# A change to a kernel

A Trainium2 kernel in raw Bass. Each change is traced through the code before it is run; then its result is given, and at the end why.

## The inputs

The reference program's inputs, by name, type and shape:

~~~text
x: float32 [16, 128, 256]
ctx_1024: float32 [16, 128, 256]
mask_BxS2_ff1: float32 [16, 128]
L0_xattn_Wq: float32 [256, 256]
L0_xattn_bq: float32 [256]
L0_xattn_Wk: float32 [256, 256]
L0_xattn_bk: float32 [256]
L0_xattn_Wv: float32 [256, 256]
L0_xattn_bv: float32 [256]
L0_xattn_Wo: float32 [256, 256]
L0_xattn_bo: float32 [256]
L0_ffn_Wr: float32 [256, 8]
L0_ffn_rb: float32 [8]
L0_ffn_W1: float32 [8, 256, 512]
L0_ffn_W2: float32 [8, 512, 256]
L0_ffn_W3: float32 [8, 256, 512]
L0_ffn_Ws1: float32 [256, 512]
L0_ffn_Ws2: float32 [512, 256]
L0_ffn_Ws3: float32 [256, 512]
L1_xattn_Wq: float32 [256, 256]
L1_xattn_bq: float32 [256]
L1_xattn_Wk: float32 [256, 256]
L1_xattn_bk: float32 [256]
L1_xattn_Wv: float32 [256, 256]
L1_xattn_bv: float32 [256]
L1_xattn_Wo: float32 [256, 256]
L1_xattn_bo: float32 [256]
L1_ffn_router_weight: float32 [16, 256]
L1_ffn_e_bias: float32 [16]
L1_ffn_gate_w: float32 [16, 128, 256]
L1_ffn_up_w: float32 [16, 128, 256]
L1_ffn_down_w: float32 [16, 256, 128]
L1_ffn_sh_gate_w: float32 [256, 256]
L1_ffn_sh_up_w: float32 [256, 256]
L1_ffn_sh_down_w: float32 [256, 256]
~~~

## The kernel

This version passes the check below. Parts that the changes do not touch are left out, as marked.

~~~python
from contextlib import ExitStack
import numpy as np
import concourse.bass as bass
from concourse import mybir
B, S, D = 16, 128, 256
HEADS, HD = 16, 16
P = 128
KT = D // P
BLK = 4
NBLK = B // BLK
TOK = B * S
N = BLK * S
GRP = 4
NG = HEADS // GRP
# ... lines 15 to 21 left out
TILE = 256
TILES = (TOK * TOP0 + E0 * (TILE - 1)) // TILE
# ... lines 24 to 26 left out
def program(nc, x, ctxT, maskrow, tab_in, ident_in, aw, ab, arow, rw, rrow, fw, sort_in, empty_in, sorted_x, summed, out):
# ... lines 28 to 32 left out
    ctx = ExitStack()
    with ctx:
        def sb(stack, name, shape, dt):
            return stack.enter_context(nc.sbuf_tensor(name, shape, dt))
        def sem(name):
            return ctx.enter_context(nc.semaphore(name))
# ... lines 39 to 44 left out
        ident = sb(ctx, "ident", [P, P], F32)
        stats = sb(ctx, "stats", [P, 2, BLK, 6], F32)
        meanvar = sb(ctx, "meanvar", [P, NBLK, BLK, 2], F32)
        std = sb(ctx, "std", [P, NBLK, BLK], F32)
        rstd = sb(ctx, "rstd", [P, NBLK, BLK], F32)
# ... lines 50 to 55 stand in the diff
        half_col = sb(ctx, "half_col", [P, 2], F32)
        quarter_col = sb(ctx, "quarter_col", [P, 2], F32)
        q_bias = sb(ctx, "q_bias", [P, 2], F32)
        pick_col = sb(ctx, "pick_col", [P, GRP], F32)
        first_col = sb(ctx, "first_col", [P, 1], F32)
# ... lines 61 to 63 left out
        bv_row = [sb(ctx, f"bv_row{l}", [P, D], F32) for l in range(2)]
        bo_row = [sb(ctx, f"bo_row{l}", [P, D], F32) for l in range(2)]
        NE, TOPS = [E0, E1], [TOP0, TOP1]
# ... lines 67 to 79 left out
        ctx_raw = sb(at, "ctx_raw", [P, KT, N], F32)
        ctx_hi = sb(at, "ctx_hi", [P, KT, N], F32R)
        ctx_lo = sb(at, "ctx_lo", [P, KT, N], F32R)
        aw_hi = sb(at, "aw_hi", [P, 3, KT, D], F32R)
        aw_out = sb(at, "aw_out", [P, KT, D], F32)
        aw_lo = sb(at, "aw_lo", [P, 3, KT, D], F32R)
# ... lines 86 to 106 left out
        aw_raw = sb(at, "aw_raw", [P, 2, KT * D], F32)
# ... lines 108 to 142 left out
        ft.close()
        bank = [ctx.enter_context(nc.psum_tensor(f"bank{i}", [P, 512], F32)) for i in range(8)]
        s_in = sem("s_in")
        s_ident = sem("s_ident")
        s_first = sem("s_first")
        s_x = [sem(f"s_x{n}") for n in range(NBLK)]
        s_store = sem("s_store")
        s_set = sem("s_set")
        s_mask = sem("s_mask")
        s_vset = sem("s_vset")
        s_cols = sem("s_cols")
        s_picks = sem("s_picks")
        s_wsplit = [sem(f"s_route_split{l}") for l in range(2)]
# ... lines 156 to 162 stand in the diff
              for l in range(2)]
        FF = [stage_sems(["w_in0", "w_in1", "w_hi", "w_lo", "up", "act", "hid", "hhi", "hlo", "y", "acc",
                          "route"], l) for l in range(2)]
        RT = {n: sem(n) for n in ("rprod", "rT", "rturn", "rcopy", "rfun_in", "rfun")}
        TS = stage_sems(["const_in", "const", "pick", "rank", "idx", "scatter", "tlabel", "w_in0", "w_in1",
                         "w_in2", "w_in3", "w_hi", "w_lo",
                         "x_in0", "x_in1", "xT", "xhi", "xlo", "up", "act", "hid", "hhi", "hlo", "down", "ycopy",
                         "y_out0", "y_out1", "add"], "tile")
# ... lines 171 to 201 stand in the diff
            return it * STEPS + ls
# ... lines 203 to 215 stand in the diff
        @block.sync
        def _(sp):
# ... lines 218 to 231 stand in the diff
            def later_constants():
                sp.dma_start(mask_col[:], maskrow.rearrange("o (b t) -> (o t) b", t=S),
                             allow_slow_non_contiguous=True).then_inc(s_in, 16)
                sp.dma_start(bo_row[0][:], arow[0][1:2, :].to_broadcast([P, D])).then_inc(s_in, 16)
                sp.dma_start(bias_col[1][:], ab[1]).then_inc(s_in, 16)
                sp.dma_start(bv_row[1][:], arow[1][0:1, :].to_broadcast([P, D])).then_inc(s_in, 16)
                sp.dma_start(bo_row[1][:], arow[1][1:2, :].to_broadcast([P, D])).then_inc(s_in, 16)
                for l in range(2):
                    sp.dma_start(route_w[l][:], rw[l]).then_inc(s_in, 16)
                    sp.dma_start(route_b[l][:], rrow[l].to_broadcast([P, NE[l]])).then_inc(s_in, 16)
            for l in range(2):
                a, f, J = AT[l], FF[l], JT[l]
                if l > 0:
                    sp.wait_ge(TS["w_lo"], 2 * TILES - 2)
                    sp.dma_start(ctx_raw[:], ctxT[:, :, 0:N]).then_inc(a["ctx_in"], 16)
                    sp.wait_ge(TS["ycopy"], TILES)
                for i, w in enumerate(W_ORDER[l]):
# ... lines 249 to 255 stand in the diff
                    for q in range(2):
                        sp.wait_ge(TS[f"y_out{q}"], 32 * ((TILES + 1 - q) // 2))
                    for n in range(NBLK):
                        src = summed[1 + N * n:1 + N * (n + 1), :].rearrange("(b s) d -> s b d", s=S)
# ... lines 260 to 262 left out
                for n in range(NBLK - 1):
                    sp.wait_ge(a["ctx_lo"], n + 1)
                    sp.dma_start(ctx_raw[:], ctxT[:, :, n * N + N:n * N + 2 * N]).then_inc(a["ctx_in"], 16)
                if l == 0:
# ... lines 267 to 273 left out
                    src = empty_row[:, 0, 0:D].unsqueeze(1).to_broadcast([P, (TOK + TILE) // P, D])
# ... lines 275 to 277 left out
                for par in range(2):
# ... lines 279 to 285 stand in the diff
                        if isinstance(it, int) and it == 0:
# ... lines 287 to 289 left out
                        rows = sorted_x[ds(j * TILE, TILE), :] if not isinstance(it, int) else \
                            sorted_x[j * TILE:(j + 1) * TILE, :]
                        sp.dma_start(xs[:, q], rows.rearrange("(c p) d -> p c d", p=P)).then_inc(TS[f"x_in{q}"], 16)
# ... lines 293 to 314 left out
        def _(pool):
            def add_bias(m, n, bo, a):
                pool.wait_ge(LN["ln_xn"], 4 * (NBLK * m + n) + 4)
                rows = xres[:, BLK * n:BLK * (n + 1), :]
                nc.gpsimd.tensor_tensor(rows, rows, bo[:].unsqueeze(1).to_broadcast([P, BLK, D]),
                                        ALU.add).then_inc(a["xbo"], 1)
# ... lines 321 to 328 left out
            def context_low(a, m):
                pool.wait_ge(a["ctx_hi"], m + 1)
                nc.gpsimd.tensor_tensor(ctx_lo[:], ctx_raw[:], ctx_hi[:].bitcast(F32),
                                        ALU.subtract).then_inc(a["ctx_lo"], 1)
# ... lines 333 to 384 left out
            nc.gpsimd.memset(eps_col[:], EPS).then_inc(s_set, 1)
            nc.gpsimd.memset(zero_col[:], 0.0).then_inc(s_set, 1)
            pool.wait_ge(s_set, 2)
            def split_routers():
              for l in range(2):
                nc.gpsimd.tensor_copy(route_wr[l][:, :, 0, :], route_w[l][:]).then_inc(s_wsplit[l], 1)
                pool.wait_ge(s_wsplit[l], 1)
                nc.gpsimd.tensor_tensor(route_wr[l][:, :, 1, :], route_w[l][:],
                                        route_wr[l][:, :, 0, :].bitcast(F32), ALU.subtract).then_inc(s_wsplit[l], 1)
# ... lines 394 to 400 stand in the diff
                        nc.gpsimd.tensor_tensor(k_full[:, m % 2, r, :], qk[:, r, :], rope_b[:, r, :],
                                                ALU.subtract).then_inc(a["kk"], 1)
                    else:
                        nc.gpsimd.tensor_tensor(qk[:, r, :], qk[:, r, :], rope_b[:, r, :],
                                                ALU.subtract).then_inc(a["rot"], 1)
                def three_parts(b):
                    pool.wait_ge(a["max"], NG * (b + 1))
# ... lines 408 to 414 left out
                    nc.gpsimd.tensor_tensor(rest, full, hi, ALU.subtract).then_inc(a["low3"], 1)
# ... lines 416 to 418 left out
                    nc.gpsimd.tensor_tensor(lo, rest, mid, ALU.subtract).then_inc(a["low3"], 1)
# ... lines 420 to 422 left out
                nc.gpsimd.memset(v_full[:, :, :, :, HD], 1.0).then_inc(a["vset"], 1)
# ... lines 424 to 447 stand in the diff
                        pool.wait_ge(a["turn"], 12)
# ... lines 449 to 459 left out
        def _(act):
            def deviation(m, n):
# ... lines 462 to 475 stand in the diff
            def router_copy(l, n):
                rows = slice(0, 2 * NE[l])
# ... lines 478 to 537 left out
            for l in range(2):
                a, f, J = AT[l], FF[l], JT[l]
                def weights_high(steps):
                    for i in steps:
                        act.wait_ge(a[f"aw_in{i % 2}"], 16 * (i // 2 + 1))
                        nc.scalar.activation(aw_hi[:, W_ORDER[l][i]].rearrange("p k d -> p (k d)"), aw_raw[:, i % 2, :],
                                             ACT.Copy).then_inc(a["aw_hi"], 1)
                def context_high(m):
                    act.wait_ge(a["ctx_in"], m * 16 + 16)
                    if m:
# ... lines 548 to 554 stand in the diff
                            for h in range(2):
                                nc.scalar.activation(q_half[:, m % 2, u % 2, h, :], qk[:, u % 2, :], ACT.Copy,
                                                     scale=half_col[:, h:h + 1]).then_inc(a[f"q{u % 2}set"], 1)
# ... lines 558 to 579 left out
                def output_turned_copy(b):
                    act.wait_ge(a["oT"], b + 1)
# ... lines 582 to 600 stand in the diff
                            exponential(b, 0)
# ... lines 602 to 604 left out
                        if b < B:
                            exponential(b, 2)
# ... lines 607 to 619 stand in the diff
                        if b == 14:
                            deviation(2 * l + 1, 2)
                        if b == B:
# ... lines 623 to 651 stand in the diff
                    normal(2, 1)
                    for item in (Q0, Q1):
                        unit_out(0, item)
                    high(2, 1)
# ... lines 656 to 701 left out
        def _(dve):
# ... lines 703 to 708 left out
            def scales(m, n):
                dve.wait_ge(LN["ln_std"], (NBLK * m + n) + 1)
                nc.vector.reciprocal(rstd[:, n, :], std[:, n, :]).then_inc(LN["ln_rstd"], 1)
# ... lines 712 to 719 stand in the diff
                                            xT_hi[:, k, cols].bitcast(F32), ALU.subtract).then_inc(LN["ln_lo"], 1)
            def route(l, f):
                E, K = NE[l], TOPS[l]
                W = E + 8 - K
                done = [0]
                def link(ins):
                    done[0] += 1
                    ins.then_inc(f["route"], 1)
                    dve.wait_ge(f["route"], done[0])
# ... lines 729 to 740 left out
                else:
# ... lines 742 to 746 left out
                    best, pair = r1[0][:], r1[1][:]
# ... lines 748 to 863 left out
            def tiles_back(n):
                dve.wait_ge(s_x[n], 32)
                rows = xres[:, BLK * n:BLK * (n + 1), :]
                nc.vector.tensor_tensor(rows, xn_all[:, BLK * n:BLK * (n + 1), 0:D], rows, ALU.add).then_inc(TS["add"], 1)
                dve.wait_ge(TS["add"], n + 1)
            def acc(f, it, ls, subs, first):
                par, n = divmod(ls, NBLK)
                for sub in subs:
# ... lines 872 to 874 left out
                    rows = xres[:, BLK * n + sub, :]
# ... lines 876 to 904 left out
            def picks():
                dve.wait_ge(s_ident, 16)
                nc.vector.tensor_reduce(half_col[:], ident[:].rearrange("p (r j d) -> p j r d", r=NG, j=2), AX.XY,
                                        ALU.add).then_inc(s_cols, 1)
                strips = ident[:].rearrange("p (r c) -> p r c", r=NG)
                nc.vector.tensor_reduce(pick_col[:], strips[:, :, 0:3 * GRP].rearrange("p r (k h) -> p h r k", k=3), AX.XY,
                                        ALU.add).then_inc(s_cols, 1)
                nc.vector.tensor_reduce(first_col[:], strips[:, :, 0], AX.X, ALU.add).then_inc(s_cols, 1)
                dve.wait_ge(s_cols, 3)
                nc.vector.tensor_scalar(quarter_col[:], half_col[:], 0.25, None, ALU.mult).then_inc(s_cols, 1)
                nc.vector.tensor_copy(first_row[:], first_col[:].to_broadcast([P, P])).then_inc(s_cols, 1)
                dve.wait_ge(s_cols, 5)
            def pick_rows():
                nc.vector.tensor_copy(ident_bf[:], ident[:]).then_inc(s_picks, 1)
                nc.vector.tensor_copy(pick[:], pick_col[:].unsqueeze(2).to_broadcast([P, GRP, P])).then_inc(s_picks, 1)
            for l in range(2):
                a, f, J = AT[l], FF[l], JT[l]
# ... lines 922 to 933 stand in the diff
                    dve.wait_ge(a["proj"], u + 1)
# ... lines 935 to 954 left out
                def values(m, item):
                    h = (V0, V1).index(item)
                    if m == 0:
                        dve.wait_ge(a["vset"], 2)
                    dve.wait_ge(a["vps"], 2 * m + h + 1)
                    src = bank[unit_bank(l, m, item)]
                    for c in range(2):
                        nc.vector.tensor_tensor(v_full[:, m % 2, 2 * h + c, :, 0:HD],
                                                src[:, D * c:D * (c + 1)].rearrange("p (h d) -> p h d", h=HEADS),
                                                bv_row[l][:].rearrange("p (h d) -> p h d", h=HEADS),
                                                ALU.add).then_inc(a["v"], 1)
# ... lines 966 to 973 stand in the diff
                    for r in range(NG):
                        dve.wait_ge(a["score"], b + 1)
                        nc.vector.tensor_reduce(low_f[:, b % 2, r, :],
                                                bank[r][:].rearrange("p (h t) -> p h t", h=GRP), AX.X, ALU.max,
                                                negate=True).then_inc(a["max"], 1)
# ... lines 979 to 990 left out
                def next_statistics(n):
                    dve.wait_ge(a["xadd"], BLK * (n + 1))
# ... lines 993 to 1000 stand in the diff
                            scales(2 * l + 1, 0)
# ... lines 1002 to 1060 stand in the diff
                    tiles_back(1)
# ... lines 1062 to 1067 stand in the diff
                    tiles_back(3)
# ... lines 1069 to 1077 stand in the diff
                scales(2 * l + 1, NBLK - 1)
                low(2 * l + 1, NBLK - 1)
# ... lines 1080 to 1111 left out
        def _(pe):
            def rows_turned(m, n, k):
                pe.wait_ge(LN["ln_xn"], 4 * (NBLK * m + n) + 4)
                for t in range(BLK):
                    src = xn_all[:, BLK * n + t, 0:D] if m % 2 else xn[:, n % 2, t, :]
                    last = nc.tensor.transpose(bank[ln_bank(m, n, k)][:, P * t:P * (t + 1)],
                                               src[:, P * k:P * (k + 1)], ident[:])
                last.then_inc(LN["ln_T"], 1)
# ... lines 1120 to 1141 left out
            def down(f, J, it, ls, first):
# ... lines 1143 to 1146 left out
                for sub in range(BLK):
                    rows = slice(P * sub, P * (sub + 1))
# ... lines 1149 to 1214 left out
            def experts(l, f, J, it, first, final):
                for ls in range(STEPS):
                    if ls + 1 < STEPS:
                        up(l, f, J, it, ls + 1, first)
                    elif not final:
                        up(l, f, J, it + 1, 0, False)
                    down(f, J, it, ls, first)
# ... lines 1222 to 1228 stand in the diff
                    if item in (K0, K1):
                        pe.wait_ge(a["ctx_lo"], m + 1)
                        right = (lambda k: ctx_hi[:, k, :], lambda k: ctx_lo[:, k, :])
                    else:
                        pe.wait_ge(LN["ln_lo"], 2 * (NBLK * 2 * l + m + 1))
                        cols = slice(N * m, N * (m + 1))
                        right = (lambda k: xT_hi[:, k, cols], lambda k: xT_lo[:, k, cols])
                    products(bank[unit_bank(l, m, item)][:], (wt(aw_hi), wt(aw_lo)), right).then_inc(a["proj"], 1)
                def values(m, item):
                    pe.wait_ge(a["ctx_lo"], m + 1)
                    h = (V0, V1).index(item)
                    for c in range(2):
                        rows = slice(P * (2 * h + c), P * (2 * h + c + 1))
                        last = products(bank[unit_bank(l, m, item)][:, D * c:D * (c + 1)],
                                        (lambda k: ctx_hi[:, k, rows], lambda k: ctx_lo[:, k, rows]),
                                        (lambda k: aw_hi[:, V_W, k, :], lambda k: aw_lo[:, V_W, k, :]))
                    last.then_inc(a["vps"], 1)
                def make_item(m, item):
                    if item in (X0, X1):
                        rows_turned(2 * l, m, (X0, X1).index(item))
                    elif item in (V0, V1):
                        values(m, item)
                    else:
                        unit(m, item)
                def scores(b):
# ... lines 1254 to 1263 left out
                    for u in range(KT):
                        for h in range(2):
                            for r in range(NG):
                                rows = slice(32 * r, 32 * r + 32)
# ... lines 1268 to 1271 left out
                    if l == 1:
                        for r in range(NG):
                            rows = slice(32 * r, 32 * r + 32)
# ... lines 1275 to 1278 left out
                def scores_turned(b):
                    n, c = divmod(b, BLK)
                    if b >= 1:
                        pe.wait_ge(a["exp"], NG * b)
                    if b >= 2:
# ... lines 1284 to 1292 stand in the diff
                            rows = slice(32 * r, 32 * r + 32)
                            nc.tensor.matmul(bank[4 + r][:, 256 * u:256 * u + 256], k_full[rows, n % 2, u, cols],
                                             q_half[rows, n % 2, u, :, cols], start=(u == 0), stop=False)
                    pe.wait_ge(a["lowcopy"], b + 1)
                    for h in range(GRP):
                        for r in range(NG):
                            rows = slice(32 * r, 32 * r + 32)
# ... lines 1300 to 1302 left out
                def banks_read(m, item):
                    if item in (X0, X1):
                        pe.wait_ge(LN["ln_lo"], 2 * (NBLK * 2 * l + m) + (X0, X1).index(item) + 1)
# ... lines 1306 to 1316 stand in the diff
                                     stop=True).then_inc(a["lowT"], 1)
                def weighed(b):
                    n, c = divmod(b, BLK)
                    pe.wait_ge(a["exp"], NG * (b + 1))
# ... lines 1321 to 1350 left out
                def projected(b):
# ... lines 1352 to 1354 left out
                    else:
                        pe.wait_ge(a["exp"], NG * B)
                    if b >= 1:
                        pe.wait_ge(a["xadd"], b)
                    if b == 0:
                        pe.wait_ge(a["aw_in2"], 16)
                    for k in range(KT):
                        last = nc.tensor.matmul(bank[6][:, 0:D], oT[:, b % 2, k, :], aw_out[:, k, :],
                                                start=(k == 0), stop=(k == KT - 1))
# ... lines 1364 to 1379 stand in the diff
                        if made and b + 1 < B:
                            lows_turned(b + 1)
                        if 1 <= b <= B:
                            turned_back(b - 1)
                        if not made and b + 1 < B:
# ... lines 1385 to 1393 stand in the diff
                        if 1 <= b <= B:
# ... lines 1395 to 1410 left out
                def router_turn(n):
                    pe.wait_ge(RT["rT"], NBLK * l + n + 1)
                    for t in range(BLK):
                        at_col = 2 * E * (BLK * n + t)
                        last = nc.tensor.transpose(bank[7][:, at_col:at_col + 2 * E],
# ... lines 1416 to 1468 stand in the diff
                pe.wait_ge(a["xadd"], B)
# ... lines 1470 to 1502 left out
def kernel(**inputs):
# ... lines 1504 to 1514 left out
    arrays["ctxT"] = tiles(a["ctx_1024"].reshape(TOK, D).T)
# ... lines 1516 to 1534 left out
    rows = [np.arange(E0) * TILE, (np.arange(E0)[None, :] < np.arange(E0)[:, None]).reshape(-1), np.arange(TILES)]
# ... lines 1536 to 1544 left out
    def unit(linear, gated, out):
        return np.concatenate([flat(linear), flat(gated), flat(out)], axis=1)
# ... lines 1547 to 1561 left out
    sorted_x = nc.dram_tensor("sorted_x", (TILES * TILE, XW), _mybir.dt.float32, kind="Internal").ap()
# ... lines 1563 to 1568 left out
~~~

## The check

Each version is built for the chip and then run in the instruction-level simulator with its race detector on. The run must end, and the outputs must be finite and agree with the reference within bounds. A version can fail by a data race, a semaphore race, a deadlock, NaN or inf, wrong values, a read of memory that it has not written, or a refusal by the build. The simulator fills memory that was never written with NaN and refuses most reads of bytes that still belong to an earlier tile.

## Change 1, to the kernel above

~~~diff
--- before.py
+++ after.py
@@ -50,6 +50,7 @@
         shift = sb(ctx, "shift", [P, NBLK, BLK], F32)
         eps_col = sb(ctx, "eps_col", [P, 1], F32)
         zero_col = sb(ctx, "zero_col", [P, 1], F32)
+        spare_col = sb(ctx, "spare_col", [P, 1], F32)
         rope_tab = sb(ctx, "rope_tab", [P, 2, 2, S], F32)
         empty_row = sb(ctx, "empty_row", [P, 2, XW], F32)
         first_row = sb(ctx, "first_row", [P, P], BF16)
@@ -156,7 +157,7 @@
         def stage_sems(names, l):
             return {n: sem(f"{n}_{l}") for n in names}
         LN = {n: sem(n) for n in ("ln_stat", "ln_var", "ln_std", "ln_rstd", "ln_xn", "ln_T", "ln_hi", "ln_lo")}
-        AT = [stage_sems(["aw_in0", "aw_in1", "aw_in2", "aw_hi", "aw_lo", "ctx_in", "ctx_hi", "ctx_lo",
+        AT = [stage_sems(["aw_in0", "aw_in1", "aw_in2", "aw_hi", "aw_lo", "aw_lov", "ctx_in", "ctx_hi", "ctx_lo",
                           "proj", "rope", "rot", "q0set", "q1set", "kk", "vps", "vset", "v",
                           "score", "max", "low3", "lowT", "lowset", "lowcopy", "turn", "exp", "pv", "ocopy", "oback", "rden", "o",
                           "oT", "ocopied", "wo", "xadd", "xbo"], l)
@@ -171,31 +172,36 @@
         def ln_bank(m, n, k):
             if m % 2:
                 return ((4, 5), (2, 3), (4, 5), (6, 5))[n][k]
-            if m == n == 0:
-                return k
-            return (6 if (m, n) in ((0, 2), (2, 0), (2, 1)) else 4) + k
+            if n < 2:
+                return ((0, 2), (6, 6))[m // 2][n] + k
+            return slot_bank(m // 2, n, (X0, X1)[k])
         NSORT = P + E0 + E0 * E0 + TILES + 1
         PAIRS = TILES // 2
-        NW = 3
         JT = [2, 1]
         Q_W, K_W, V_W = range(3)
         W_FROM = [[0, 2, 4], [0, 1, 2]]
         OUT_FROM = [5, 3]
         W_ORDER = [[K_W, Q_W, V_W], [K_W, V_W, Q_W]]
-        KV_WEIGHTS = 2
         PAIR = [r ^ 1 for r in range(32)]
         K0, K1, Q0, Q1, V0, V1, X0, X1 = "k0", "k1", "q0", "q1", "v0", "v1", "x0", "x1"
-        def build_at(l, b):
-            if b < 3:
-                return (1,) + ((K0, K1), (Q0, Q1), (V0, V1))[b]
-            m, s = (b + 1) // BLK + 1, (b + 1) % BLK
-            if l == 0:
-                if b == 6:
-                    return 3, X0, X1
-                return (m,) + ((K0, V0), (K1, V1), (Q0, Q1))[s] if m < NBLK and s < 3 else None
-            return (m,) + ((X0, X1), (K0, K1), (Q0, Q1), (V0, V1))[s] if m < NBLK else None
-        def unit_no(m, item):
-            return 4 * m + (K0, K1, Q0, Q1).index(item)
+        PLAN = [{0: ((1, K0), (1, K1)), 1: ((1, Q0), (1, Q1)), 2: ((1, V0), (1, V1)),
+                 3: ((2, K0), (2, X0)), 4: ((2, K1), (2, X1)), 5: ((2, Q0), (2, Q1)), 6: ((2, V0), (2, V1)),
+                 7: ((3, K0), (3, X0)), 8: ((3, K1), (3, X1)), 9: ((3, Q0), (3, Q1)), 10: ((3, V0),), 11: ((3, V1),)},
+                {0: ((1, Q0),), 1: ((1, Q1),), 2: ((2, X0), (2, X1)),
+                 3: ((2, K0),), 4: ((2, K1),), 5: ((2, Q0), (2, Q1)), 6: ((2, V0), (2, V1)),
+                 7: ((3, K0), (3, X0)), 8: ((3, K1), (3, X1)), 9: ((3, Q0), (3, Q1)), 10: ((3, V0),), 11: ((3, V1),)}]
+        AHEAD = [((0, K0), (0, K1), (0, Q0), (0, Q1)),
+                 ((0, K0), (0, K1), (1, K0), (1, K1), (0, Q0), (0, Q1))]
+        def items_of(l, b):
+            return PLAN[l].get(b, ())
+        UNIT_ORDER = [[p for p in AHEAD[l] + tuple(q for b in sorted(PLAN[l]) for q in PLAN[l][b])
+                       if p[1] in (K0, K1, Q0, Q1)] for l in range(2)]
+        def unit_no(l, m, item):
+            return UNIT_ORDER[l].index((m, item))
+        def slot_bank(l, m, item):
+            for pair in PLAN[l].values():
+                if (m, item) in pair:
+                    return 4 + pair.index((m, item))
         HALF = UNITS // 2
         STEPS = 2 * NBLK
         def step_no(it, ls):
@@ -203,13 +209,11 @@
         def tile_no(it, ls, j, J):
             return it * (STEPS * J) + (ls * J + j)
         def unit_bank(l, m, item):
-            if m == 0 and l == 0:
-                return {K0: 4, K1: 5, Q0: 6, Q1: 7, V0: 4, V1: 5}[item]
-            if m == 0:
+            if l == 0 and m == 0:
+                return {K0: 4, K1: 5, Q0: 6, Q1: 7, V0: 2, V1: 3}[item]
+            if l == 1 and (m == 0 or m == 1 and item in (K0, K1, V0, V1)):
                 return {K0: 0, K1: 1, V0: 2, V1: 3, Q0: 4, Q1: 5}[item]
-            if l == 1 or m == 1:
-                return {K0: 4, K1: 5, V0: 4, V1: 5, Q0: 4, Q1: 5}[item]
-            return {K0: 4, V0: 5, K1: 4, V1: 5, Q0: 4, Q1: 5}[item]
+            return slot_bank(l, m, item)
         def router_bank(n):
             return (0, 1, 4, 4)[n]
         block = ctx.enter_context(nc.Block())
@@ -218,14 +222,14 @@
             def load_x(n):
                 sp.dma_start(xres[:, BLK * n:BLK * (n + 1), :],
                              x[BLK * n:BLK * (n + 1)].rearrange("b s d -> s b d")).then_inc(s_x[n], 16)
+            sp.dma_start(ctx_raw[:], ctxT[:, :, 0:N]).then_inc(AT[0]["ctx_in"], 16)
+            sp.dma_start(aw_raw[:, 0, :], aw[0][:, W_FROM[0][W_ORDER[0][0]], :]).then_inc(AT[0]["aw_in0"], 16)
             load_x(0)
             sp.dma_start(ident[:], ident_in).then_inc(s_ident, 16)
-            sp.dma_start(ctx_raw[:], ctxT[:, :, 0:N]).then_inc(AT[0]["ctx_in"], 16)
-            sp.dma_start(aw_raw[:, 0, :], aw[0][:, W_FROM[0][W_ORDER[0][0]], :]).then_inc(AT[0]["aw_in0"], 16)
             sp.dma_start(aw_raw[:, 1, :], aw[0][:, W_FROM[0][W_ORDER[0][1]], :]).then_inc(AT[0]["aw_in1"], 16)
-            load_x(1)
             sp.dma_start(rope_tab[:], tab_in).then_inc(s_first, 16)
             sp.dma_start(bias_col[0][:], ab[0]).then_inc(s_first, 16)
+            load_x(1)
             sp.dma_start(bv_row[0][:], arow[0][0:1, :].to_broadcast([P, D])).then_inc(s_first, 16)
             load_x(2)
             load_x(3)
@@ -249,7 +253,7 @@
                     if l == 0 and i < 2:
                         continue
                     if i >= 2:
-                        sp.wait_ge(a["aw_lo"], i - 1)
+                        sp.wait_ge(a["aw_lo"], 1)
                     sp.dma_start(aw_raw[:, i % 2, :], aw[l][:, W_FROM[l][w], :]).then_inc(a[f"aw_in{i % 2}"], 16)
                 sp.dma_start(aw_out[:].rearrange("p k d -> p (k d)"), aw[l][:, OUT_FROM[l], :]).then_inc(a["aw_in2"], 16)
                 if l == 1:
@@ -279,7 +283,8 @@
                     sp.dma_start(w_raw[:, par, 0:768 * J], fw[l][par + (0 if l else SHARED), :, :]).then_inc(f[f"w_in{par}"], 16)
                 if l == 0:
                     sp.wait_ge(LN["ln_lo"], 2 * NBLK)
-                    sp.wait_ge(a["aw_lo"], NW)
+                    sp.wait_ge(a["aw_lo"], 2)
+                    sp.wait_ge(a["aw_lov"], 1)
                     sp.dma_start(sort_c[:], sort_in).then_inc(TS["const_in"], 16)
                     def tile_x(it, q):
                         j = it * 2 + q
@@ -394,7 +399,7 @@
             for l in range(2):
                 a, f = AT[l], FF[l]
                 def rotate(m, item):
-                    u = unit_no(m, item)
+                    u = unit_no(l, m, item)
                     pool.wait_ge(a["rope"], 3 * u + 3)
                     r = u % 2
                     if item in (K0, K1):
@@ -424,24 +429,28 @@
                 pool.wait_ge(a["vset"], 2)
                 pool.wait_ge(a["lowset"], 1)
                 if l == 0:
-                    context_low(a, 0)
-                    for item in (K0, K1, Q0, Q1):
+                    rotate(0, K0)
+                    pool.wait_ge(a["aw_hi"], 3)
+                    nc.gpsimd.tensor_tensor(aw_lo[:, V_W].rearrange("p k d -> p (k d)"), aw_raw[:, 0, :],
+                                            aw_hi[:, V_W].rearrange("p k d -> p (k d)").bitcast(F32),
+                                            ALU.subtract).then_inc(a["aw_lov"], 1)
+                    for item in (K1, Q0, Q1):
                         rotate(0, item)
+                context_low(a, 1)
                 three_parts(0)
-                context_low(a, 1)
                 for b in range(B):
                     if b + 1 < B:
                         three_parts(b + 1)
-                    made = build_at(l, b)
-                    for item in made[1:] if made and l == 0 else ():
-                        if item in (K0, K1, Q0, Q1):
-                            rotate(made[0], item)
-                    if b in ((2, 5), (2, 6))[l]:
+                    if b in ((2, 6), (0, 6))[l]:
                         context_low(a, 2 + b // 4)
                     if b == 1 and l == 0:
                         pool.wait_ge(s_in, 16 * 9)
-                    if b in (1, 3, 5, 10):
-                        add_bias(2 * l, (1, 3, 5, 10).index(b), bo_row[l], a)
+                    if b in (1, 3, 7, 10):
+                        add_bias(2 * l, (1, 3, 7, 10).index(b), bo_row[l], a)
+                    if l == 0:
+                        for m, item in items_of(l, b):
+                            if item in (K0, K1, Q0, Q1):
+                                rotate(m, item)
                     if l == 0 and b == 11:
                         split_routers()
                     if b == 13:
@@ -462,14 +471,16 @@
                 act.wait_ge(LN["ln_var"], 4 * (NBLK * m + n) + 4)
                 nc.scalar.activation(std[:, n, :], meanvar[:, n, :, 1], ACT.Sqrt,
                                      bias=eps_col[:]).then_inc(LN["ln_std"], 1)
+            def root_table():
+                nc.scalar.activation(spare_col[:], eps_col[:], ACT.Sqrt)
             def normal(m, n):
                 act.wait_ge(LN["ln_rstd"], 2 * (NBLK * m + n) + 2)
                 for t in range(BLK):
                     dst = xn_all[:, BLK * n + t, 0:D] if m % 2 else xn[:, n % 2, t, :]
                     nc.scalar.activation(dst, xres[:, BLK * n + t, :], ACT.Identity, bias=shift[:, n, t:t + 1],
                                          scale=rstd[:, n, t:t + 1]).then_inc(LN["ln_xn"], 1)
-            def high(m, n):
-                for k in range(KT):
+            def high(m, n, halves=range(KT)):
+                for k in halves:
                     act.wait_ge(LN["ln_T"], 2 * (NBLK * m + n) + k + 1)
                     nc.scalar.activation(xT_hi[:, k, N * n:N * (n + 1)], bank[ln_bank(m, n, k)][:],
                                          ACT.Copy).then_inc(LN["ln_hi"], 1)
@@ -548,7 +559,7 @@
                         act.wait_ge(a["vps"], 2 * m)
                     nc.scalar.activation(ctx_hi[:], ctx_raw[:], ACT.Copy).then_inc(a["ctx_hi"], 1)
                 def unit_out(m, item):
-                    u = unit_no(m, item)
+                    u = unit_no(l, m, item)
                     if l == 0:
                         if item in (Q0, Q1):
                             act.wait_ge(a["rot"], 2 * m + (u % 2) + 1)
@@ -582,19 +593,15 @@
                     nc.scalar.activation(oT[:, b % 2].rearrange("p k t -> p (k t)"), bank[7][:, 0:KT * P],
                                          ACT.Copy).then_inc(a["ocopied"], 1)
                 def attend():
-                    context_high(1)
                     low_copy(0)
                     for b in range(B + 2):
-                        made, before = build_at(l, b), build_at(l, b - 1) if b else None
                         if b >= 2:
                             output_turned_copy(b - 2)
-                        for item in before[1:] if before and l == 0 else ():
-                            if item in (Q0, Q1):
-                                unit_out(before[0], item)
-                        if b == 5:
-                            normal(2 * l, 3)
-                        if l == 1 and b == 1:
-                            normal(2, 2)
+                        for m, item in items_of(l, b - 1):
+                            if l == 0 and item in (Q0, Q1):
+                                unit_out(m, item)
+                        if b in ((3, 5), (1, 4))[l]:
+                            normal(2 * l, 2 + b // 4)
                         if b in (14, 15, B):
                             normal(2 * l + 1, b - 14)
                         if b < B:
@@ -607,13 +614,16 @@
                             exponential(b, 3)
                         if b + 1 < B:
                             low_copy(b + 1)
-                        for item in made[1:] if made and l == 1 else ():
-                            if item in (K0, K1, Q0, Q1):
-                                unit_out(made[0], item)
-                        if made and made[1] == X0:
-                            high(2 * l, made[0])
-                        if b in ((2, 5), (2, 6))[l]:
+                        if b in ((2, 6), (0, 6))[l]:
                             context_high(2 + b // 4)
+                        for m, item in items_of(l, b):
+                            if l == 1 and item in (K0, K1, Q0, Q1):
+                                unit_out(m, item)
+                            elif item in (X0, X1):
+                                high(2 * l, m, [(X0, X1).index(item)])
+                        if l == 0 and b == 0:
+                            deviation(0, 2)
+                            deviation(0, 3)
                         if b == 12:
                             deviation(2 * l + 1, 0)
                             deviation(2 * l + 1, 1)
@@ -623,29 +633,30 @@
                             high(2 * l + 1, 0)
                             high(2 * l + 1, 1)
                 if l == 0:
+                    root_table()
+                    context_high(0)
+                    weights_high([0])
                     deviation(0, 0)
                     normal(0, 0)
-                    context_high(0)
-                    weights_high(range(2))
+                    weights_high([1])
                     high(0, 0)
+                    weights_high([2])
+                    for item in (Q0, Q1):
+                        unit_out(0, item)
+                    context_high(1)
                     deviation(0, 1)
                     normal(0, 1)
-                    weights_high(range(2, NW))
                     high(0, 1)
-                    for item in (Q0, Q1):
-                        unit_out(0, item)
-                    deviation(0, 2)
-                    deviation(0, 3)
-                    normal(0, 2)
-                    high(0, 2)
                 else:
                     context_high(0)
-                    weights_high(range(KV_WEIGHTS))
-                    weights_high(range(KV_WEIGHTS, NW))
+                    weights_high(range(3))
                     for item in (K0, K1):
                         unit_out(0, item)
+                    context_high(1)
                     deviation(2, 0)
                     normal(2, 0)
+                    for item in (K0, K1):
+                        unit_out(1, item)
                     act.wait_ge(s_vset, 3)
                     high(2, 0)
                     deviation(2, 1)
@@ -712,8 +723,8 @@
                 dve.wait_ge(LN["ln_rstd"], 2 * (NBLK * m + n) + 1)
                 nc.vector.scalar_tensor_tensor(out=shift[:, n, :], in0=meanvar[:, n, :, 0], scalar=-1.0,
                                                in1=rstd[:, n, :], op0=ALU.mult, op1=ALU.mult).then_inc(LN["ln_rstd"], 1)
-            def low(m, n):
-                for k in range(KT):
+            def low(m, n, halves=range(KT)):
+                for k in halves:
                     dve.wait_ge(LN["ln_hi"], 2 * (NBLK * m + n) + k + 1)
                     cols = slice(N * n, N * (n + 1))
                     nc.vector.tensor_tensor(xT_lo[:, k, cols], bank[ln_bank(m, n, k)][:],
@@ -922,12 +933,13 @@
                 def weights_low(steps):
                     for i in steps:
                         w = W_ORDER[l][i]
+                        done = a["aw_lov"] if w == V_W else a["aw_lo"]
                         dve.wait_ge(a["aw_hi"], i + 1)
                         nc.vector.tensor_tensor(aw_lo[:, w].rearrange("p k d -> p (k d)"), aw_raw[:, i % 2, :],
                                                 aw_hi[:, w].rearrange("p k d -> p (k d)").bitcast(F32),
-                                                ALU.subtract).then_inc(a["aw_lo"], 1)
+                                                ALU.subtract).then_inc(done, 1)
                 def unit_build(m, item):
-                    u = unit_no(m, item)
+                    u = unit_no(l, m, item)
                     r, q = u % 2, item in (Q0, Q1)
                     if l == 1 and item != Q0:
                         return
@@ -966,8 +978,14 @@
                 def made_item(m, item):
                     if item in (V0, V1):
                         values(m, item)
+                    elif item in (X0, X1):
+                        low(2 * l, m, [(X0, X1).index(item)])
                     else:
                         unit_build(m, item)
+                def context_low():
+                    dve.wait_ge(a["ctx_hi"], 1)
+                    nc.vector.tensor_tensor(ctx_lo[:], ctx_raw[:], ctx_hi[:].bitcast(F32),
+                                            ALU.subtract).then_inc(a["ctx_lo"], 1)
                 def lowest(b):
                     if b >= 2:
                         dve.wait_ge(a["low3"], 4 * (b - 1))
@@ -993,8 +1011,11 @@
                     statistics(2 * l + 1, n)
                 def attend():
                     for b in range(B + 2):
-                        if 1 <= b < B - 1:
+                        if b < B - 1:
                             lowest(b + 1)
+                        if l == 0 and b == 1:
+                            scales(0, 2)
+                            scales(0, 3)
                         if b in (10, 11, 14):
                             next_statistics((10, 11, 14).index(b))
                         if b == 13:
@@ -1002,59 +1023,51 @@
                             scales(2 * l + 1, 1)
                         if b == 15:
                             scales(2 * l + 1, 2)
-                        made = build_at(l, b)
-                        if made and made[1] == X0:
-                            made = None
+                        made = items_of(l, b)
                         if 1 <= b <= B:
                             output(b - 1)
                         if made:
-                            made_item(made[0], made[1])
+                            made_item(*made[0])
                         if b >= 2:
                             residual(b - 2)
-                        if made:
-                            made_item(made[0], made[2])
-                        if build_at(l, b) and made is None:
-                            low(2 * l, build_at(l, b)[0])
+                        if len(made) > 1:
+                            made_item(*made[1])
                         if b == B:
                             low(2 * l + 1, 0)
                             low(2 * l + 1, 1)
                 if l == 0:
+                    context_low()
+                    weights_low([0])
                     dve.wait_ge(s_x[0], 16)
                     statistics(0, 0)
                     scales(0, 0)
-                    weights_low(range(2))
+                    picks()
+                    dve.wait_ge(s_first, 16 * 2)
+                    unit_build(0, K0)
+                    weights_low([1])
                     low(0, 0)
-                    picks()
+                    for item in (K1, Q0, Q1):
+                        unit_build(0, item)
+                    dve.wait_ge(s_first, 16 * 3)
+                    for item in (V0, V1):
+                        values(0, item)
                     dve.wait_ge(s_x[1], 16)
                     statistics(0, 1)
-                    dve.wait_ge(s_first, 16 * 3)
-                    unit_build(0, K0)
+                    pick_rows()
                     scales(0, 1)
-                    for item in (K1, Q0, Q1):
-                        unit_build(0, item)
+                    lowest(0)
                     low(0, 1)
                     for n in range(2, NBLK):
                         dve.wait_ge(s_x[n], 16)
                         statistics(0, n)
-                    weights_low(range(2, NW))
-                    lowest(0)
-                    for n in range(2, NBLK):
-                        scales(0, n)
-                    pick_rows()
-                    for item in (V0, V1):
-                        values(0, item)
-                    low(0, 2)
-                    lowest(1)
                 else:
-                    dve.wait_ge(a["ctx_hi"], 1)
-                    nc.vector.tensor_tensor(ctx_lo[:], ctx_raw[:], ctx_hi[:].bitcast(F32),
-                                            ALU.subtract).then_inc(a["ctx_lo"], 1)
-                    weights_low(range(KV_WEIGHTS))
+                    context_low()
+                    weights_low(range(2))
                     first_constants()
                     pick_rows()
                     tiles_back(0)
                     statistics(2, 0)
-                    weights_low(range(KV_WEIGHTS, NW))
+                    weights_low([2])
                     scales(2, 0)
                     for item in (V0, V1):
                         values(0, item)
@@ -1062,6 +1075,7 @@
                     statistics(2, 1)
                     low(2, 0)
                     scales(2, 1)
+                    values(1, V0)
                     tiles_back(2)
                     statistics(2, 2)
                     unit_build(0, Q0)
@@ -1069,9 +1083,9 @@
                     statistics(2, 3)
                     lowest(0)
                     low(2, 1)
+                    values(1, V1)
                     scales(2, 2)
                     scales(2, 3)
-                    lowest(1)
                 attend()
                 next_statistics(NBLK - 1)
                 low(2 * l + 1, 2)
@@ -1222,7 +1236,7 @@
             for l in range(2):
                 a, f, J = AT[l], FF[l], JT[l]
                 def unit(m, item):
-                    u = unit_no(m, item)
+                    u = unit_no(l, m, item)
                     w, r = (K_W, Q_W)[item in (Q0, Q1)], u % 2
                     def wt(part):
                         return lambda k: part[:, w, k, P * r:P * (r + 1)]
@@ -1284,9 +1298,8 @@
                         pe.wait_ge(a["ocopied"], b - 1)
                     if b >= 3:
                         pe.wait_ge(a["xadd"], b - 2)
-                    made = build_at(l, b - 1) if b else None
-                    for item in made[1:] if made else ():
-                        banks_read(made[0], item)
+                    for m, item in items_of(l, b - 1):
+                        banks_read(m, item)
                     cols = slice(S * c, S * (c + 1))
                     for u in range(KT):
                         for r in range(NG):
@@ -1306,11 +1319,11 @@
                     elif item in (V0, V1):
                         pe.wait_ge(a["v"], 4 * m + 2 * (V0, V1).index(item) + 2)
                     elif l == 0:
-                        pe.wait_ge(a["rope"], 3 * unit_no(m, item) + 2)
+                        pe.wait_ge(a["rope"], 3 * unit_no(l, m, item) + 2)
                     elif item in (K0, K1):
-                        pe.wait_ge(a["kk"], 2 * m + unit_no(m, item) % 2 + 1)
+                        pe.wait_ge(a["kk"], 2 * m + unit_no(l, m, item) % 2 + 1)
                     else:
-                        pe.wait_ge(a[f"q{unit_no(m, item) % 2}set"], 2 * m + 2)
+                        pe.wait_ge(a[f"q{unit_no(l, m, item) % 2}set"], 2 * m + 2)
                 def lows_turned(b):
                     pe.wait_ge(a["low3"], 4 * (b + 1))
                     nc.tensor.matmul(bank[1][:, 0:P], low_col[:, b % 2, :], ident_bf[:], start=True,
@@ -1364,16 +1377,18 @@
                     last.then_inc(a["wo"], 1)
                 def attend():
                     for b in range(B + 2):
-                        made = build_at(l, b)
+                        made = items_of(l, b)
                         if 1 <= b < B - 1:
                             scores(b + 1)
                         if b < B:
                             scores_turned(b)
+                        if b == 0:
+                            scores(1)
                         if 1 <= b <= B:
                             weighed(b - 1)
                         if made:
                             pe.wait_ge(a["exp"], NG * b + 1)
-                            make_item(made[0], made[1])
+                            make_item(*made[0])
                         if b == B:
                             for k in range(KT):
                                 rows_turned(2 * l + 1, 0, k)
@@ -1385,9 +1400,9 @@
                             lows_turned(b + 1)
                         if b >= 2:
                             projected(b - 2)
-                        if made:
+                        if len(made) > 1:
                             pe.wait_ge(a["exp"], NG * b + 2)
-                            make_item(made[0], made[2])
+                            make_item(*made[1])
                         if b == B:
                             for k in range(KT):
                                 rows_turned(2 * l + 1, 1, k)
@@ -1416,53 +1431,60 @@
                                                    act_sb[0:2 * E, n % 2, P * t:P * (t + 1)], ident[0:2 * E, 0:2 * E])
                     last.then_inc(RT["rturn"], 1)
                 if l == 0:
+                    pe.wait_ge(a["aw_lo"], 1)
+                    unit(0, K0)
                     pe.wait_ge(s_ident, 16)
                     for k in range(KT):
                         rows_turned(0, 0, k)
+                    unit(0, K1)
                     pe.wait_ge(a["aw_lo"], 2)
+                    unit(0, Q0)
+                    unit(0, Q1)
+                    pe.wait_ge(a["aw_lov"], 1)
+                    values(0, V0)
+                    values(0, V1)
+                    pe.wait_ge(s_cols, 5)
+                    banks_read(0, V0)
+                    banks_read(0, V1)
+                    scores(0)
+                    for k in range(KT):
+                        pe.wait_ge(a["max"], NG)
+                        rows_turned(0, 1, k)
+                    pe.wait_ge(s_picks, 2 * l + 2)
+                    lows_turned(0)
                     for item in (K0, K1, Q0, Q1):
-                        unit(0, item)
-                    for k in range(KT):
-                        banks_read(0, (K0, K1)[k])
-                        rows_turned(0, 1, k)
+                        banks_read(0, item)
+                    banks_read(1, X0)
+                    banks_read(1, X1)
                 else:
-                    pe.wait_ge(a["aw_lo"], KV_WEIGHTS)
-                    for item in (K0, K1, V0, V1):
-                        make_item(0, item)
+                    pe.wait_ge(a["aw_lo"], 1)
+                    make_item(0, K0)
+                    make_item(0, K1)
+                    pe.wait_ge(a["aw_lov"], 1)
+                    make_item(0, V0)
+                    make_item(0, V1)
+                    for item in (K0, K1):
+                        banks_read(0, item)
+                        make_item(1, item)
                     for k in range(KT):
                         rows_turned(2, 0, k)
-                    pe.wait_ge(a["aw_lo"], NW)
+                    banks_read(0, V0)
+                    make_item(1, V0)
+                    pe.wait_ge(a["aw_lo"], 2)
                     unit(0, Q0)
                     unit(0, Q1)
                     for k in range(KT):
                         banks_read(0, (X0, X1)[k])
                         rows_turned(2, 1, k)
-                pe.wait_ge(s_cols, 5)
-                for item in (K0, K1, Q0, Q1, X0, X1):
-                    banks_read(0, item)
-                if l == 0:
-                    scores(0)
-                    pe.wait_ge(a["aw_lo"], NW)
-                    for item, rows in ((V0, X0), (V1, X1)):
-                        banks_read(1, rows)
-                        values(0, item)
-                    for k in range(KT):
-                        rows_turned(0, 2, k)
-                    pe.wait_ge(s_picks, 2 * l + 2)
-                    lows_turned(0)
-                    scores(1)
-                    banks_read(0, V0)
                     banks_read(0, V1)
-                    banks_read(2, X0)
-                    banks_read(2, X1)
-                else:
-                    banks_read(0, V0)
-                    banks_read(0, V1)
+                    make_item(1, V1)
+                    pe.wait_ge(s_cols, 5)
+                    for m, item in ((0, Q0), (0, Q1), (0, X0), (0, X1), (1, K0), (1, K1), (1, V0), (1, V1)):
+                        banks_read(m, item)
                     pe.wait_ge(s_vset, 3)
                     scores(0)
                     pe.wait_ge(s_picks, 2 * l + 2)
                     lows_turned(0)
-                    scores(1)
                     banks_read(1, X0)
                     banks_read(1, X1)
                 attend()
~~~

### Trace

1. Hunks in order.
- `spare_col`: new [P,1] SBUF column.
- `aw_lov`: new semaphore per layer.
- `PLAN`, `AHEAD`, `UNIT_ORDER`, `slot_bank`, `ln_bank`, `unit_bank`: new slots, unit numbers and PSUM banks.
- SP: context and first weight load first, `load_x(1)` moves after `bias_col`; the third weight load waits `aw_lo` 1; `sort_c` waits `aw_lo` 2 and `aw_lov` 1.
- Pool: makes layer 0's V low part, no longer `context_low(a, 0)`; bias slots become (1,3,7,10).
- ACT: `root_table`, halves of `high`, new prologues and slots.
- DVE: `context_low`, halves of `low`, new prologues, a wait `s_first` 32 before `unit_build(0, K0)`.
- PE: new prologues, `scores(1)` inside `attend`, (1,K) and (1,V) of layer 1 built early.

2. Space: `spare_col` adds 4 bytes per partition before padding; growth is small.

3. `root_table` reads `eps_col`, which Pool sets with `nc.gpsimd.memset(eps_col[:], EPS).then_inc(s_set, 1)`. Does ACT wait on `s_set` first? The old first call, `deviation(0, 0)`, also reads `eps_col`, and its printed wait is on `ln_var` only. An ACT wait may stand in the omitted lines 478 to 537. Open, not decided. `spare_col` itself has one writer and no reader.

4. Weights, layer 0. `W_ORDER` is K, Q, V. DVE lowers K (`aw_lo` 1) and Q (`aw_lo` 2); Pool lowers V (`aw_lov` 1) after `aw_hi` 3. The V load into `aw_raw` slot 0 needs K's readers finished. `aw_lo` 1 says DVE read it, and DVE itself waited `aw_hi` 1, so ACT had too. In layer 1, i=0 is K (`aw_lo` 1), i=1 is V (`aw_lov` 1), i=2 is Q (`aw_lo` 2). Slot 0 is again K's, so wait 1 fits.

5. Context buffers. `ctx_lo` now gets its first increment from DVE and later ones from Pool. Can they swap? Pool's `context_low(a, 1)` waits `ctx_hi` 2, ACT's `context_high(1)` waits `ctx_in` 32, and SP sends that load after `sp.wait_ge(a["ctx_lo"], n + 1)` with n=0. The chain orders them. Overwriting `ctx_hi` waits `vps` 2m; PE issues K before V of the same block, and the Trainium skill's TensorE page says matmuls complete in program order.

6. Start constants. SP issues, all on `s_first`:
`sp.dma_start(rope_tab[:], tab_in).then_inc(s_first, 16)`
`sp.dma_start(bias_col[0][:], ab[0]).then_inc(s_first, 16)`
then `load_x(1)` on its own semaphore, then
`sp.dma_start(bv_row[0][:], arow[0][0:1, :].to_broadcast([P, D])).then_inc(s_first, 16)`.
DVE now has `dve.wait_ge(s_first, 16 * 2)` before `unit_build(0, K0)`, and 16 * 3 before `values`. Does 32 mean that the first two landed? Something would have to hold the third back. Between the second and third SP issues only `load_x(1)`, a DMA start with no wait in its printed body. So all three can be in flight: total 48.

7. The Trainium skill's DMA page says completion is not FIFO per issuing engine, and that two DMAs in flight sharing a semaphore let an early wait pass on the later one's increments. Here 32 can be met as 16 (`rope_tab`) plus 16 (`bv_row`) with `bias_col[0]` not landed, or by a mix of partial counts. The old wait was 48, the sum, which no subset meets. A wait that different increments can meet therefore stands in layer 0's DVE prologue. Does another wait cover it? Before it DVE waits `ctx_hi`, `aw_hi`, `s_x[0]`, `s_ident`, `s_cols` and the LN chain; none depends on `s_first`. The printed `s_in` wait on Pool is `16 * 9`, equal to all nine loads, so it has no such gap.

8. Layer 0 banks. K0 4, K1 5, Q 6 and 7, rows (0,0) in 0 and 1, V in 2 and 3. `scores(0)` follows Q's `ln_lo` 2 and `banks_read` of V0, V1. Rows (0,1) in banks 2 and 3 wait `max` 4. Before `attend`, `banks_read(1, X0)` and `(1, X1)` wait `ln_lo` 3 and 4, so `scores(1)` at b=0 finds them read. Slots use banks 4 and 5 after `exp` 4b+1 and 4b+2, and `scores_turned(b)` waits for the items of b-1.

9. Layer 0 attend trips. b=0: (1,K0) is unit 4, (1,K1) unit 5. b=3: (2,K0) writes `k_full` half 0 only after its `proj`, which follows `scores_turned(3)` on PE. b=11: (3,V1) precedes `weighed(12)` at b=13. `normal(0, 2)` at b=3 needs `scales(0, 2)` at DVE b=1, which needs `deviation(0, 2)` at ACT b=0. Bias for block 2 at Pool b=7 precedes residual(8) at b=10. No fault.

10. Layer 1 prologue. PE runs, before `scores(0)`, the list ending in `(1, V0), (1, V1)` through `banks_read`. For (1,V1) this is `pe.wait_ge(a["v"], 4 * m + 2 * 1 + 2)` = 8. Each `values` call adds 2: (0,V0) 2, (0,V1) 4, (1,V0) 6, (1,V1) 8. Where does DVE call `values(1, V1)`? The order is `statistics(2, 3)`, `lowest(0)`, `low(2, 1)`, `values(1, V1)`. `lowest(0)` holds `dve.wait_ge(a["score"], b + 1)` = 1.

11. The producer of layer 1's first `score` is by its name `scores(0)`; its incrementing line is left out. PE waits for `v` 8 before `scores(0)`, while DVE waits for `score` 1 before `values(1, V1)`. `PLAN[1]` holds no (1,V) item, so `v` stops at 6. That is a cycle, on every schedule that reaches layer 1.

12. Weighing. Two faults stand. The deadlock is certain, but lies in layer 1, after a full layer and its tiles. The `s_first` wait lies in the first instructions of DVE in layer 0, and a detector of semaphore races looks at the wait itself, since its increments are unordered whatever the timing. That one is met first. The forecast is a semaphore race on `s_first` at 32 of 48, with the layer 1 deadlock as the next likely result if the detector treats loads of one queue as ordered.

Verdict before the run: it fails with a semaphore race (chance of passing: 2 in 100).

### Result

The version failed with a semaphore race.

~~~text
SemaphoreRace: DVE (I-2385) waits for semaphore $102 s_first >= 32, which can be met by SP (I-57) (incremented it to 16), SP (I-58) (incremented it to 32) and also by SP (I-58) (incremented it to 32), SP (I-60) (incremented it to 48): on hardware the wait may pass after either.
~~~

## Trying a fix

Steps 6 and 7 found it: DVE (I-2385) waits `s_first >= 32`, which SP's I-57 and I-58 or I-58 and I-60 can meet. The wait must count 48, all three loads. Steps 10 and 11's cycle needs `values(1, V1)` before `lowest(0)`.

~~~diff
--- before.py
+++ after.py
@@ -1043,5 +1043,5 @@
                     scales(0, 0)
                     picks()
-                    dve.wait_ge(s_first, 16 * 2)
+                    dve.wait_ge(s_first, 16 * 3)
                     unit_build(0, K0)
                     weights_low([1])
@@ -1082,7 +1082,7 @@
                     tiles_back(3)
                     statistics(2, 3)
+                    values(1, V1)
                     lowest(0)
                     low(2, 1)
-                    values(1, V1)
                     scales(2, 2)
                     scales(2, 3)
~~~

No subset of the three loads reaches 48. In layer 1, PE makes (1, V1) after needing only `low(2, 0)`, `scales(2, 1)` and `v` 4, all earlier on DVE, so `v` reaches 8 before `scores(0)`. No count or space total changes. The remaining risk is a buffer hazard in the left-out lines, or `root_table` reading `eps_col` without a wait, since the first fault may have hidden either. A pass is more likely than not. Chance of passing: 66 in 100.

The patched version passed the check.

The run confirms both edits together, neither alone; the patched version was not run on a chip. The race is cured, with more order than needed: `unit_build(0, K0)` now waits for `bv_row[0]`, which it likely does not read. That gives up this overlap and leaves the second `s_first, 16 * 3` redundant. The try's "must count 48" is too strict: with `bv_row[0]` on a semaphore of its own, the wait for 32 would be sound. The forecast's "needing only" is false: `values` on PE also has `pe.wait_ge(a["ctx_lo"], m + 1)`, met by Pool for m=1.

## Why change 1 failed

The deciding rule is on the Trainium skill's DMA page: completion is not FIFO per issuing engine, and DMAs in flight on one semaphore let a wait for part of the count pass on the wrong increments. Before the change DVE waited for the full 48 ahead of `unit_build(0, K0)`.

The second fault's rule: where PE waits for DVE's `v` before it makes `score`, DVE must put no wait for that `score` ahead of the work that raises `v`. Before the change, layer 1 made (1, V0) and (1, V1) inside `attend`, after `scores(0)`.

A chip could be harmed by the page's rule: DVE may build K0 before its table or bias has landed. That K0's build reads them is inferred from the names and the wait, since most of `unit_build` is left out. Not run.

The trace in hindsight. The forecast was right. Steps 6 and 7 decided it. Step 7's example pair was `rope_tab` with `bv_row`; the message prints another pair, and the same arithmetic allows both.

Step 3 rested on left-out lines; the repair leaves `root_table` alone and passes, so the simulator found no race on `eps_col`. Step 11 took the `score` increment from a left-out line. Its cycle holds on the printed waits, but the failing run stopped at the semaphore race, and no run had the first edit alone, so the deadlock was never seen. The patched version lacks the cycle: `values(1, V1)` stands before `lowest(0)`, so `v` can reach 8 before DVE waits for `score` 1.

To carry over. When a wait counts on a semaphore that several DMAs share, check that the waited value is the sum of all increments that can have come by then. For a partial sum, give the counted DMAs their own semaphore, or order each uncounted increment after the wait or after the counted ones; being later on one queue does not order it.
